# A change to a kernel

A Trainium2 kernel in raw Bass. Each change is traced through the code before it is run; then its result is given, and at the end why.

## The inputs

The reference program's inputs, by name, type and shape:

~~~text
L0_attn_h_t: float32 [8, 1024, 256]
L0_attn_W_DQ: float32 [256, 32]
L0_attn_b_DQ: float32 [32]
L0_attn_W_UQ: float32 [32, 1024]
L0_attn_b_UQ: float32 [1024]
L0_attn_W_DKV: float32 [256, 32]
L0_attn_b_DKV: float32 [32]
L0_attn_W_UK: float32 [32, 1024]
L0_attn_b_UK: float32 [1024]
L0_attn_W_UV: float32 [32, 1024]
L0_attn_b_UV: float32 [1024]
L0_attn_W_QR: float32 [32, 256]
L0_attn_b_QR: float32 [256]
L0_attn_W_KR: float32 [256, 32]
L0_attn_b_KR: float32 [32]
L0_attn_W_O: float32 [1024, 256]
L0_attn_b_O: float32 [256]
L0_ffn_g_info: float32 [12, 2, 256]
L0_ffn_W_qkv: float32 [256, 768]
L0_ffn_W_proj: float32 [256, 256]
L0_ffn_b_proj: float32 [256]
~~~

## The kernel

This version passes the check below. Parts that the changes do not touch are left out, as marked.

~~~python
import concourse.bass as bass
from concourse import mybir
from contextlib import ExitStack
F32 = mybir.dt.float32
F32R = mybir.dt.float32r
ALU = mybir.AluOpType
ACT = mybir.ActivationFunctionType
AX = mybir.AxisListType
B, S, D = 8, 1024, 256
HA, CA, DK = 8, 32, 128
HB, DB, REG = 16, 16, 5
P = 128
NC = S // P
HALF = S // 2
KD = D // P
QA_, QB_ = HA // 4, HB // 4
GA, GB = 2 * QA_, 2 * QB_
GROUPS = GA + GB
BIG = float(2.0 ** 60)
SCALE_A = float((DK + CA) ** -0.5)
SCALE_B = float(DB ** -0.5)
EPS = 1e-5
PART_K, PART_Q = (0, 0, 1), (0, 1, 0)
A_DIMS = 3 * CA
A_MAX_ROWS = A_DIMS + 2
A_ROWS = A_MAX_ROWS + 2 * HA
B_DIMS = 3 * DB
B_MAX_ROWS = B_DIMS + 2
B_ROWS = B_MAX_ROWS + 2
STEPS_A, STEPS_B = GA * NC, GB * NC
STEPS = STEPS_A + STEPS_B
PARTS = 4
STORES = ("cq", "qk0", "kt0", "kb", "qk1", "kt1", "qk2", "qk3")
RING = 4
COS_PARTS = 8
SILENT = ("x", "t", "ln", "root", "inv", "cq", "first", "cosroot", "cos", "draw")
PRIMED = 1
RS_AT, RT_AT, RV_AT, RX_AT = 5, 11, 14, 19
PO_B, PO_A = (45, 47, 53, 55), (13, 14, 15, 16)
QUADS = STEPS_A // 4
PACK = QB_ // 2
ROOT_OPS = 5
def max_units(kind, g):
    return [("m" + kind, g, a, c, kh, e) for c in range(4) for a in range(2) for kh in range(2) for e in range(2)]
def heads_of(kind, g):
    return (g // 2, g % 2) if kind == "a" else (g % QB_, g // QB_)
# ... lines 47 to 71 left out
def pass_jobs():
    extra = []
    for g in range(GA):
        units = max_units("a", g)
        extra += units[:2] + ([("fa", "a", g - 1)] if g else []) + units[2:]
    pairs = [extra[i:i + 2] for i in range(0, len(extra), 2)]
    out = [("t", 0, 0), ("t", 0, 1)]
    for b in range(B):
        jobs = pass_batch(b)
        if b >= 2:
            n = len(pairs) // (B - 2)
            mine = pairs[(b - 2) * n:(b - 1) * n] if b + 1 < B else pairs[(b - 2) * n:]
            if b + 1 == B:
                jobs.insert(len(jobs) - 4, ("fa", "a", GA - 1))
            for i in reversed(range(len(mine))):
                at = 3 + i * (len(jobs) - (4 if b + 1 < B else 10)) // len(mine)
                jobs[at:at] = mine[i]
        out += jobs
    return out
def unit_slots():
    few = {RS_AT, RS_AT + 1, RT_AT, RT_AT + 1, *range(RV_AT, RV_AT + NC // 2), *PO_B}
    counts_a = [4 if k in PO_A else 6 for k in range(STEPS_A)]
    rest = (GROUPS * 4 * NC - sum(counts_a) - 3 * len(few), STEPS_B - len(few))
    counts_b, i = [], 0
    for k in range(STEPS_B):
        counts_b.append(3 if k in few else (i + 1) * rest[0] // rest[1] - i * rest[0] // rest[1])
        i += k not in few
    order = [("a", 2), ("a", 3)] + [("b", g) for g in range(GB)] + [("a", 0), ("a", 1)]
    stream = [u for kind, g in order for u in max_units(kind, g)]
    units, ends, at = [], [[] for _ in range(STEPS)], 0
    for k, n in enumerate(counts_a + counts_b):
        units.append(stream[at:at + n])
        for i in range(at, at + n):
            if i % (4 * NC) == 4 * NC - 1:
                kind, g = order[i // (4 * NC)]
                ends[(k + 1) % STEPS].append(("fa", kind, g))
        at += n
    assert at == len(stream)
    return units, ends
UNITS, FA = unit_slots()
def lay(step, units, fa, sizes, behind):
    i, n = sizes[0], sizes[0] + sizes[1]
    step[0] += units[:i]
    step[1] += units[i:n]
    step[2] = fa + (units[n:] + step[2] if behind else step[2] + units[n:])
def jobs_b(more):
    s = [[[] for _ in range(PARTS)] for _ in range(STEPS_B)]
    s[3][3].append(("dn", QUADS - 1))
    for hf in range(2):
        s[RS_AT + hf][2].append(("rs", hf))
        s[RT_AT + hf][2].append(("rt", hf))
    for c in range(NC):
        s[RV_AT + c // 2][2].append(("rv", c))
    for c, at in enumerate(PO_B):
        s[at][2].append(("po", c))
    for k in range(STEPS_B):
        units = [u for u in UNITS[STEPS_A + k] if more or u[0] == "mb"]
        fa = [j for j in FA[STEPS_A + k] if more or j[1] == "b"]
        registers = RV_AT <= k < RV_AT + NC // 2
        sizes = (2, 0) if registers or (units and units[0][0] == "ma") else (2, 1)
        lay(s[k], units, fa, sizes, registers)
    return s
def jobs_a(first):
    s = [[[] for _ in range(PARTS)] for _ in range(STEPS_A)]
    for i in range(QUADS - 1):
        s[4 * i + 7][3].append(("dn", i))
    if not first:
        for c, at in enumerate(PO_A):
            s[at][2].append(("po", 4 + c))
    for k in range(STEPS_A):
        units = [u for u in UNITS[k] if not first or u[0] == "mb"]
        fa = [j for j in FA[k] if not first or j[1] == "b"]
        sizes = (2, 1) if units and units[0][0] == "ma" else (2, 0) if k in PO_A else (3, 0)
        lay(s[k], units, fa, sizes, False)
    return s
def halves_order(slots):
    out = []
    for step in slots:
        pair, last = [], 1
        for part in step[0:2]:
            last = part[-1][5] if part and part[-1][0] == "mb" else last
            pair.append((1 - last, last))
        out.append(pair)
    return out
def banks(slots):
    out = []
    for k, step in enumerate(slots):
        of = 2 if len(slots) == STEPS_B and RV_AT <= k < RV_AT + NC // 2 else 3
        out += [(j, of) for part in step for j in part if j[0] != "rv" or j[1] == 0]
    return out
def index(jobs, used=(0, 0, 0, 0)):
    used, at, turn = list(used), {}, 0
    for j, of in jobs:
        bank = 2 if j[0] == "rv" else turn % of
        at[j] = bank, used[bank]
        used[bank] += 1
        turn = turn if j[0] == "rv" else bank + 1
    return at, tuple(used)
def less(a, b):
    return tuple(x - y for x, y in zip(a, b))
TAIL = [("po", c) for c in range(4, NC)]
PASS = pass_jobs()
AT_PASS, U_PASS = index([(j, 4) for j in PASS if j[0] not in SILENT])
JOBS_A0, JOBS_A = jobs_a(True), jobs_a(False)
JOBS_B, JOBS_LAST = jobs_b(True), jobs_b(False)
ORDER_B, ORDER_LAST = halves_order(JOBS_B), halves_order(JOBS_LAST)
AT_A0, R0 = index(banks(JOBS_A0), U_PASS)
AT_B, U_B = index(banks(JOBS_B), R0)
AT_A, U_A = index(banks(JOBS_A), U_B)
LOOP = less(U_A, R0)
R1 = tuple(x + (B - 1) * y for x, y in zip(R0, LOOP))
AT_LAST, U_LAST = index(banks(JOBS_LAST), R1)
AT_TAIL, _ = index([(j, 3) for j in TAIL], U_LAST)
class Spot:
    def __init__(self, at, b=None):
        (self.bank, self.fixed), self.b = at, b
    def before(self):
        return self.fixed if self.b is None else self.b * LOOP[self.bank] + self.fixed
    def upto(self):
        return self.fixed + 1 if self.b is None else self.b * LOOP[self.bank] + (self.fixed + 1)
def pass_spot(job):
    return Spot(AT_PASS[job])
def a_spot(n, b, job):
    return Spot(AT_A0[job]) if b is None else Spot(AT_A[job], b)
def b_spot(b, last, job):
    return Spot(AT_LAST[job]) if last else Spot(AT_B[job], b)
def dn_spot(n, i):
    if i + 1 < QUADS:
        return a_spot(n, n - 1 if n else None, ("dn", i))
    return b_spot(n, n + 1 == B, ("dn", i))
def tail_spot(job):
    return Spot(AT_TAIL[job])
class Tally:
    def __init__(self, eng, sem):
        self.eng, self.sem, self.base, self.n = eng, sem, 0, 0
    def link(self, ins):
        self.n += 1
        ins.then_inc(self.sem, 1)
    def settle(self):
        self.eng.wait_ge(self.sem, self.base + self.n)
def build(nc, io, out):
    ctx = ExitStack()
    with ctx:
        program(nc, ctx, io, out)
def program(nc, ctx, io, out):
    def sb(name, shape, dt=F32):
        return ctx.enter_context(nc.sbuf_tensor(name, shape, dt))
    def pb(name, cols):
        return ctx.enter_context(nc.psum_tensor(name, [P, cols], F32))
    def sem(name):
        return ctx.enter_context(nc.semaphore(name))
    def dram(name, shape):
        return nc.dram_tensor(name, shape, F32, kind="Internal").ap()
# ... lines 225 to 237 left out
    with nc.sbuf_tensor("early", [P, 12288], F32) as early_:
        early = early_[:, :]
    KB = sb("KB", [P, QB_ * 2, S], F32R)
    QB = sb("QB", [P, QB_ * 2, S], F32R)
    KA = sb("KA", [P, HA, S], F32R)
    QA = sb("QA", [P, S], F32R)
    PT = sb("PT", [P, 2, 4, HALF])
    PTx = sb("PTx", [P, 2, 4, HALF])
    VB = sb("VB", [P, NC, HB // 2, 3 * DB])
    VA = sb("VA", [P, NC, CA])
    SUM = sb("SUM", [P, 2, 4, HALF])
    DEN = sb("DEN", [P, 2, HALF])
    XR = sb("XR", [P, NC // 2, D])
    OA = sb("OA", [P, QA_, S])
    OB = sb("OB", [P, PACK, S])
    OS = sb("OS", [P, HALF])
    RB = sb("RB", [P, 2, HALF])
    with nc.sbuf_tensor("stg", [P, 2, S], F32) as stg_:
        stg = stg_
    PRT = sb("PRT", [P, NC, P])
    Z = sb("Z", [P, 2 * QB_ * 144], F32R)
    latT = sb("latT", [P, S])
    Wqkv = sb("Wqkv", [P, KD, 3 * D])
    Wlat = sb("Wlat", [P, KD, 96])
    Wp = sb("Wp", [P, PACK, D])
    halves = sb("halves", [P, 2])
    NA = sb("NA", [P, QA_, D])
    Gk = sb("Gk", [97, HA, CA])
    Gb = sb("Gb", [97, HA])
    cst = sb("cst", [P, D])
    ident = sb("ident", [P, P])
    ones32 = sb("ones32", [P, 32])
    bdkv = sb("bdkv", [P, CA])
    blat = sb("blat", [96, 1])
    mx = sb("mx", [P, 2, 16, 2])
    nmx = sb("nmx", [P, 16])
    sh = sb("sh", [16, 2, P])
    RC = sb("RC", [P, 2, 2, 16])
    rmx = sb("rmx", [P, 2])
    ORn = sb("ORn", [P, PACK, 8])
    rt1 = sb("rt1", [P, PACK, 2, 8])
    rt2 = sb("rt2", [P, 2, PACK, 8])
    rvs = sb("rvs", [P, PACK, 2, 8])
    def of_v(c, h):
        q = h // 4
        return VB[:, c, q // 2 * 4 + h % 4, q % 2 * DB:q % 2 * DB + 2 * DB]
    def values_of(c):
        return VB[:, c].rearrange("p h (w d) -> p h w d", w=3)[:, :, 0:3:2, :]
    SR = latT
    Zb = Z[:, :].rearrange("p (i c) -> p i c", c=144)
    o = [0]
    def take(n):
        o[0] += n
        return early[:, o[0] - n:o[0]]
    Lp = take(HA * 97).rearrange("p (h c) -> p h c", h=HA)
    Rp = take(HA * 33).rearrange("p (h c) -> p h c", h=HA)
    KRp = take(HA * 33).rearrange("p (h c) -> p h c", h=HA)
    sel = take(97)
    Wuv = take(HA * CA).rearrange("p (h c) -> p h c", h=HA)
    Wo = take(HA * D).rearrange("p (h c) -> p h c", h=HA)
    buv = take(HA)
    buvb = take(HA * P).rearrange("p (h c) -> p h c", h=HA)
    bo = take(D)
    bp = take(D)
    g_bc = take(D)
    g_sq = take(D)
    wq_x = take(KD * (D + HB)).rearrange("p (k c) -> p k c", k=KD)
    masks = take(4 * 64).rearrange("p (s w c) -> p s w c", s=2, w=2)
    mask_f = take(2 * P).rearrange("p (s c) -> p s c", s=2)
    one_row = take(S)
    zero = take(16)
    NH = B * NC * HB
    n2, dots, root, newton = [take(NH) for _ in range(4)]
    lnb = take(112)
    simT, small = take(B * NC), take(64)
    stats = lnb[:, 0:48].rearrange("p (c s) -> p c s", c=NC)
    mv = [lnb[:, 48 + 16 * i:64 + 16 * i].rearrange("p (c s) -> p c s", c=NC) for i in range(2)]
# ... lines 315 to 323 left out
    O = pb("O", HALF)
    M = [pb(f"M{i}", HALF) for i in range(3)]
    M4 = [M[0], M[1], M[2], O]
    def probs(k):
        return (PT if k % 4 < 2 else PTx)[:, k % 2]
# ... lines 329 to 346 left out
    va_out = [sem(f"va_out{i}") for i in range(2)]
    vb_out = sem("vb_out")
    ld_va = sem("ld_va")
    ld_vb = sem("ld_vb")
    ones_out = sem("ones_out")
    ones_in = sem("ones_in")
    root_in = sem("root_in")
    root_out = sem("root_out")
# ... lines 355 to 369 left out
    rc_in = sem("rc_in")
    rc_done = sem("rc_done")
    rec_out = sem("rec_out")
    rb_in = [sem(f"rb_in{i}") for i in range(2)]
# ... lines 374 to 391 left out
    N_W = 16 * 16
    N_FILL = 7
    NUSE = len(STORES) // RING
    LD_C, LD_A, LD_B, LD_Z = 4 * 16, 3 * 16, 16 * 16, 6 * 16
    def wait_apart(eng, what, count):
        eng.wait_ge(what, count)
        eng.sem_inc(passed, 1)
    def prime(eng, *sems):
        for one in sems:
            eng.sem_inc(one, PRIMED)
    def store_rows(name):
        return {"cq": CA, "kb": HA}.get(name, P)
    def ring_of(b, name):
        f = STORES.index(name)
        return f % RING, 16 * (NUSE * b + f // RING)
    block = ctx.enter_context(nc.Block())
    @block.sync
    def _(sp):
        def ld(dst, src):
            sp.dma_start(dst, src).then_inc(w_in, 16)
        def load_x(b):
            for f in range(2):
                sp.dma_start(xin[:, b % 2, 4 * f:4 * f + 4, :],
                             io["x"][b, f * HALF:(f + 1) * HALF, :].rearrange("(c p) d -> p c d", p=P)
                             ).then_inc(x_in[b % 2], 16)
# ... lines 417 to 443 left out
        def store(b, name):
            buf, base = ring_of(b, name)
            dst = {"cq": cq_d, "kb": kb_d, "kt": kt_d, "qk": qk_d}[name[:2]][b]
            if name[:2] in ("kt", "qk"):
                dst = dst[int(name[2])]
            sp.dma_start(dst.rearrange("t p s -> p t s"), ring[buf][0:store_rows(name)]).then_inc(st_out[buf], 16)
        def stored(b, name):
            buf, base = ring_of(b, name)
            wait_apart(sp, st_out[buf], base + 16)
        def load_c(n):
            for i, part in enumerate(PART_Q):
                sp.dma_start(QA[CA * i:CA * i + CA].bitcast(F32), cq_d[n, part]).then_inc(ld_c, 16)
        def load_kb(n):
            sp.dma_start(KA[A_DIMS:A_MAX_ROWS].bitcast(F32), kb_d[n]).then_inc(ld_c, 16)
        def load_va(n):
            sp.dma_start(VA[:, :, :], va_d[n].rearrange("p (c i) -> p c i", c=NC)).then_inc(ld_va, 16)
        def load_vb(n):
            sp.dma_start(VB[:, :, :, :].rearrange("p c h d -> p (c h d)"), vb_d[n]).then_inc(ld_vb, 16)
        def load_a(n, q):
            for i, part in enumerate(PART_K):
                sp.dma_start(KA[CA * i:CA * i + CA, 4 * q:4 * q + 4].bitcast(F32),
                             kt_d[n, q, part].rearrange("(h i) s -> i h s", i=CA)).then_inc(ld_a[q], 16)
        def load_b(n, q):
            for side, dst, parts in ((0, QB, PART_Q), (1, KB, PART_K)):
                for e in range(2):
                    for i, part in enumerate(parts):
                        src = qk_d[n, q, part, 64 * side:64 * side + 64].rearrange("(a e d) s -> e d a s", a=2, e=2)
                        rows = slice(64 * e + DB * i, 64 * e + DB * i + DB)
                        sp.dma_start(dst[rows, 2 * q:2 * q + 2].bitcast(F32), src[e]).then_inc(ld_b[q], 16)
                    src = mask_rows[1 - side, :, n, :].unsqueeze(1).to_broadcast([2, 2, S])
                    rows = slice(64 * e + B_DIMS, 64 * e + B_MAX_ROWS)
                    sp.dma_start(dst[rows, 2 * q:2 * q + 2].bitcast(F32), src).then_inc(ld_b[q], 16)
# ... lines 476 to 496 left out
        def dens(n, kind, g):
            at = n * GROUPS + (g if kind == "a" else GA + g)
            slot = g % 2
            q, hf = heads_of(kind, g)
            cols = slice(hf * HALF, (hf + 1) * HALF)
            if kind == "a":
                for i in (2 * g, 2 * g + 1):
                    spot = dn_spot(n, i)
                    wait_apart(sp, m_free[spot.bank], spot.upto())
                sp.dma_start(den_d[slot].rearrange("w h s -> h w s"), DEN[0:P:32, :, :]).then_inc(den_out, 16)
                wait_apart(sp, den_out, at * 16 + 16)
                sp.dma_start(RC[:, slot, :, :], den_d[slot].rearrange("w h (r c) -> (h r) w c", c=16)
                             ).then_inc(rc_in, 16)
            else:
                wait_apart(sp, o_free, at + 1)
                src = OS[0:P:32, :] if q % 2 else OB[DB:P:32, q // 2, cols]
                sp.dma_start(den_d[slot, 0], src).then_inc(den_out, 16)
                wait_apart(sp, den_out, at * 16 + 16)
                sp.dma_start(RC[:, slot, 0, :], den_d[slot, 0].rearrange("h (r c) -> (h r) c", c=16)
                             ).then_inc(rc_in, 16)
        def recs(n, kind, g):
            at = n * GROUPS + (g if kind == "a" else GA + g)
            slot = g % 2
            wait_apart(sp, rc_done, at + 1)
            to = rec_d[slot] if kind == "a" else recb_d[slot, :, slot, :]
            sp.dma_start(to.rearrange("h (r c) -> h r c", c=16), RC[:, slot, 0, :]).then_inc(rec_out, 16)
            wait_apart(sp, rec_out, at * 16 + 16)
            if at >= 2:
# ... lines 525 to 530 left out
        def load_residual(b, f):
            wait_apart(sp, out_done, PRIMED + b * 32 + f * 16)
            sp.dma_start(XR[:, :, :], io["x"][b, f * HALF:(f + 1) * HALF, :].rearrange("(c p) d -> p c d", p=P)
                         ).then_inc(xr_in, 16)
        def store_out(b, f, spots):
            for spot in spots:
                wait_apart(sp, m_free[spot.bank], spot.upto())
            sp.dma_start(out[b, f * HALF:(f + 1) * HALF, :].rearrange("(c p) d -> p c d", p=P), XR[:, :, :]
                         ).then_inc(out_done, 16)
        def freed(b, q):
            wait_apart(sp, e_done, b * (2 * STEPS) + 2 * (STEPS_A + NC * (QB_ + q + 1)))
        def load_z(b):
            for q in range(QB_):
                wait_apart(sp, ld_b[q], b * LD_B + LD_B)
            wait_apart(sp, *((z_clear, 1) if b == 0 else (sr_ready, b)))
            for e in range(2):
                lo = 64 * e
                dst = Zb[:, :, 8 * e:8 * e + 8].bitcast(F32)
                src = QB[:, :, 0:8].bitcast(F32)
                sp.dma_start(dst[lo:lo + B_DIMS], src[lo:lo + B_DIMS]).then_inc(z_in, 16)
                for w in range(2):
                    to, of = lo + B_DIMS + w, lo + B_DIMS + 1 - w
                    sp.dma_start(dst[to:to + 1], src[of:of + 1]).then_inc(z_in, 16)
        def passing(j):
            kind = j[0]
# ... lines 556 to 563 left out
                    stored(0, name)
                load_c(0)
                load_a(0, 0)
                load_kb(0)
                load_a(0, 1)
                wait_apart(sp, va_out[0], 16)
                load_va(0)
            elif kind == "cq":
                wait_apart(sp, cq_split, j[1] + 1)
                store(j[1], kind)
            elif kind in STORES and j[2] == 1:
                spot = pass_spot(j)
                wait_apart(sp, m_free[spot.bank], spot.upto())
                store(j[1], kind)
            elif kind == "va":
                b, spot = j[1], pass_spot(j)
                wait_apart(sp, m_free[spot.bank], spot.upto())
                sp.dma_start(va_d[b], VAs[:, b % 2, :]).then_inc(va_out[b % 2], 16)
            elif kind == "v" and j[2] == NC - 1:
                spot = pass_spot(j)
                wait_apart(sp, m_free[spot.bank], spot.upto())
                sp.dma_start(vb_d[j[1]], VB[:, :, :, :].rearrange("p c h d -> p (c h d)")).then_inc(vb_out, 16)
            elif kind == "fa":
                shift(0, "a", j[2], pass_spot(j))
        prime(sp, out_done)
        for j in PASS:
            passing(j)
        def masks_out():
            for f in range(2):
                spot = pass_spot(("mt", f))
                wait_apart(sp, m_free[spot.bank], spot.upto())
            for s in range(2):
                sp.dma_start(mask_d[s], mask_f[:, s, :]).then_inc(mask_out, 16)
            wait_apart(sp, mask_out, 32)
            for e in range(2):
                sp.dma_start(KB[64 * e + B_MAX_ROWS:64 * e + 64, :, :].bitcast(F32),
                             ones_d.unsqueeze(1).to_broadcast([64 - B_MAX_ROWS, 2 * QB_, S])).then_inc(ones_in, 16)
            wait_apart(sp, ones_in, 32)
        def a_steps(n, b, before):
            for k in range(STEPS_A):
                for _, kind, g in FA[k]:
                    if before or kind == "b":
                        shift(n, kind, g, a_spot(n, b, ("fa", kind, g)))
                if not before:
                    if k == 0:
                        for i in range(2):
                            wait_apart(sp, va_out[i], B // 2 * 16)
                        masks_out()
                        load_b(0, 0)
                        wait_apart(sp, vb_out, B * 16)
                        load_vb(0)
                    if k == 8:
                        load_b(0, 1)
                        for i in range(RING):
                            wait_apart(sp, st_out[i], NUSE * B * 16)
                    if k == 16:
                        load_b(0, 2)
                    if k == 24:
                        load_b(0, 3)
                else:
                    if k == 1:
                        dens(b, "b", GB - 1)
                    if k == 5:
                        recs(b, "b", GB - 1)
                    if k == 7:
                        freed(b, 3)
                        load_b(n, 3)
                    if k == 16:
                        wait_apart(sp, pv_done, b * STEPS + STEPS)
                        load_vb(n)
                    if k == 18:
                        store_out(b, 1, [a_spot(n, b, ("po", c)) for c in range(4, NC)])
                if k == 25:
                    load_z(n)
                if k >= NC and k % NC == 4:
                    dens(n, "a", k // NC - 1)
                if k >= NC and k % NC == 7:
                    recs(n, "a", k // NC - 1)
        def b_steps(b, last):
            n = b + 1
            for k in range(STEPS_B):
                for _, kind, g in FA[STEPS_A + k]:
                    if kind == "b":
                        shift(b, "b", g, b_spot(b, last, ("fa", "b", g)))
                    elif not last:
                        shift(n, "a", g, b_spot(b, last, ("fa", "a", g)))
                if k >= NC and k % NC == 1:
                    dens(b, "b", k // NC - 1)
                if k == 2:
                    load_residual(b, 0)
                if k == 4:
                    dens(b, "a", GA - 1)
                if k == 7:
                    recs(b, "a", GA - 1)
                if not last:
                    if k == 10:
                        wait_apart(sp, pv_done, b * STEPS + STEPS_A)
                        load_c(n)
                        load_kb(n)
                        load_va(n)
                    if k == 16:
                        load_a(n, 0)
                    if k == 24:
                        load_a(n, 1)
                    if k > 5 * NC and k % NC == 2:
                        freed(b, k // NC - 5)
                        load_b(n, k // NC - 5)
                if k == 57:
                    store_out(b, 0, [b_spot(b, last, ("po", c)) for c in range(4)])
                if k == 59:
                    load_residual(b, 1)
                if k >= NC and k % NC == 5:
                    recs(b, "b", k // NC - 1)
        a_steps(0, None, False)
        for b in range(B - 1):
            b_steps(b, False)
            a_steps(b + 1, b, True)
        b_steps(B - 1, True)
        dens(B - 1, "b", GB - 1)
        recs(B - 1, "b", GB - 1)
        store_out(B - 1, 1, [tail_spot(("po", c)) for c in range(4, NC)])
        wait_apart(sp, out_done, PRIMED + B * 32)
    @block.gpsimd
    def _(pool):
        nc.gpsimd.memset(ident[:, :], 0.0).then_inc(ident_in, 1)
        pool.wait_ge(ident_in, 1)
        nc.gpsimd.affine_select(out=ident[:, :], in_=ident[:, :], compare_op=ALU.not_equal, fill=1.0, base=0,
                                pattern=[[-1, P]], channel_multiplier=1).then_inc(const_ready, 1)
        fills = [(one_row[:, :], 1.0), (zero[:, :], 0.0), (KA[96:P].bitcast(F32), 0.0), (latT[96:97, :], 1.0),
                 (ones32[:, :], 1.0), (VB[:, :, :, :], 1.0), (QA[96:P, :].bitcast(F32), 1.0)]
        pool.wait_ge(const_ready, 1)
        for i, (where, value) in enumerate(fills):
            nc.gpsimd.memset(where, value).then_inc(filled, 1)
            pool.wait_ge(filled, i + 1)
        def normalise(b):
            i = b % 2
            pool.wait_ge(inv_done, b + 1)
            if b >= 2:
                pool.wait_ge(t_done, 2 * (b - 2) + 2)
            for f in range(2):
                for c in range(4 * f, 4 * f + 4):
                    last = nc.gpsimd.tensor_scalar(xn[:, i, c, :], xin[:, i, c, :], mv[i][:, c, 0:1], rstd[i][:, c:c + 1],
                                                   ALU.subtract, ALU.mult)
                last.then_inc(xn_done, 1)
        def split_cq(b):
            for hf in range(2):
                spot = pass_spot(("lat", b, hf))
                wait_apart(pool, m_free[spot.bank], spot.upto())
            buf, base = ring_of(b, "cq")
            if base:
                pool.wait_ge(st_out[buf], base)
            hi, lo = ring[buf][0:CA, 0, :], ring[buf][0:CA, 1, :]
            nc.gpsimd.tensor_copy(hi.bitcast(F32R), latT[0:CA, :]).then_inc(cq_hi, 1)
            pool.wait_ge(cq_hi, b + 1)
            nc.gpsimd.tensor_tensor(lo.bitcast(F32R), latT[0:CA, :], hi, ALU.subtract).then_inc(cq_split, 1)
        for j in PASS:
            if j[0] == "inv":
                normalise(j[1])
            elif j[0] == "cq":
                split_cq(j[1])
            elif j == ("cos", B - 2, COS_PARTS - 1):
                pool.wait_ge(ext_ready, 1)
                nc.gpsimd.partition_all_reduce(small[:, 8:10], small[:, 0:2], P, bass.bass_isa.ReduceOp.max
                                               ).then_inc(ext_all, 1)
        def add_four(n, i, t):
            k, done = 4 * i + t, n * (3 * QUADS) + 3 * i
            four = SUM[:, i % 2]
            if t == 1:
                if n or i >= 2:
                    spot = dn_spot(n, i - 2) if i >= 2 else dn_spot(n - 1, QUADS - 2 + i)
                    wait_apart(pool, m_full[spot.bank], spot.upto())
            else:
                wait_apart(pool, summed, done + t - 1)
            wait_apart(pool, e_done, n * (2 * STEPS) + (2 * k + 2))
            nc.gpsimd.tensor_tensor(four, probs(k - 1) if t == 1 else four, probs(k), ALU.add).then_inc(summed, 1)
        def residual(b, f):
            part = XR[:, :, :]
            wait_apart(pool, xr_in, b * 32 + f * 16 + 16)
            nc.gpsimd.tensor_tensor(part, part, cst[:, :].unsqueeze(1).to_broadcast([P, 4, D]), ALU.add
                                    ).then_inc(xr_ready, 1)
        def scale(n, kind, g):
            at = n * GROUPS + (g if kind == "a" else GA + g)
            slot = g % 2
            q, hf = heads_of(kind, g)
            cols = slice(hf * HALF, (hf + 1) * HALF)
            wait_apart(pool, rb_in[slot], n * (GROUPS * 8) + ((g if kind == "a" else GA + g) // 2 * 16 + 16))
            wait_apart(pool, o_free, at + 1)
            if kind == "b" and q % 2:
                part, dst = OS[:, :], OB[:, q // 2, cols]
                nc.gpsimd.tensor_tensor(part, part, RB[:, slot, :], ALU.mult).then_inc(scaled, 1)
                wait_apart(pool, scaled, n * 4 + (g // 2 + 1))
                wait_apart(pool, o_done, n * GROUPS + (GA + g))
                nc.gpsimd.tensor_tensor(dst, dst, part, ALU.add).then_inc(o_done, 1)
            else:
                dst = OA[:, q, cols] if kind == "a" else OB[:, q // 2, cols]
                nc.gpsimd.tensor_tensor(dst, dst, RB[:, slot, :], ALU.mult).then_inc(o_done, 1)
        def a_steps(n, b, before):
            for i in range(QUADS):
                add_four(n, i, 1)
                if i % 2 == 0:
                    if i >= 4:
                        scale(n, "a", i // 2 - 2)
                    elif before:
                        scale(b, "b", GB - 2 + i // 2)
                add_four(n, i, 2)
                add_four(n, i, 3)
                if not before and i == 3:
                    pool.wait_ge(st_out[3], NUSE * B * 16)
                    nc.gpsimd.memset(Z[:, :].bitcast(F32), 0.0).then_inc(z_clear, 1)
        def b_steps(b, last):
            n = b + 1
            residual(b, 0)
            for g in range(GB):
                if g < 2:
                    scale(b, "a", GA - 2 + g)
                else:
                    scale(b, "b", g - 2)
            residual(b, 1)
# ... lines 782 to 789 left out
    def _(act):
        def passing(j):
# ... lines 792 to 823 left out
            elif kind == "v":
# ... lines 825 to 828 left out
                elif c == 0:
                    act.wait_ge(vb_out, b * 16)
                act.wait_ge(m_full[spot.bank], spot.upto())
                nc.scalar.activation(values_of(c), M4[spot.bank][:, 0:D].rearrange("p (h w d) -> p h w d", w=2, h=HB // 2),
# ... lines 833 to 842 left out
        act.wait_ge(root_in, 2)
        nc.scalar.activation(small[:, 32:48], small[:, 16:32], ACT.Sqrt).then_inc(root_out, 1)
        for j in PASS[2:]:
            passing(j)
        def exps(n, k, kind):
            step = n * STEPS + k
            if step >= 4:
                act.wait_ge(pv_done, step - 3)
                if 4 <= k < STEPS_A + 4:
                    j = k - 4
                    act.wait_ge(summed, n * (3 * QUADS) + (3 * (j // 4) + max(0, j % 4 - 1) + 1))
            for pair in range(2):
                act.wait_ge(s_full, n * (2 * STEPS) + (2 * k + pair + 1))
                nc.scalar.activation(probs(k)[:, 2 * pair:2 * pair + 2, :],
                                     Sg[pair][:, :].rearrange("p (j s) -> p j s", j=2), ACT.Exp,
                                     scale=SCALE_A if kind == "a" else SCALE_B).then_inc(e_done, 1)
# ... lines 859 to 871 left out
        def take_dens(n, i):
            spot, at = dn_spot(n, i), n * GROUPS + i // 2
            if i % 2 == 0 and (n or i):
                last = at - 1 if i else (n - 1) * GROUPS + (GA - 1)
                act.wait_ge(den_out, last * 16 + 16)
            act.wait_ge(m_full[spot.bank], spot.upto())
            nc.scalar.activation(DEN[:, i % 2, :], M4[spot.bank][:, :], ACT.Copy).then_inc(m_free[spot.bank], 1)
        def a_steps(n, b, before):
            for k in range(STEPS_A):
                exps(n, k, "a")
                if k == 0 and before:
                    take_out(b, "b", GB - 1)
                if k and k % NC == 0:
                    take_out(n, "a", k // NC - 1)
                if k >= 7 and k % 4 == 3:
                    take_dens(n, (k - 7) // 4)
        def b_steps(b, last):
            for k in range(STEPS_B):
# ... lines 890 to 901 left out
                if k == RT_AT - 2:
                    act.wait_ge(sr_ready, b + 1)
                    nc.scalar.activation(SR[:, :], SR[:, :], ACT.Exp, bias=rmx[:, 1:2], scale=SCALE_B
                                         ).then_inc(pr_ready, 1)
                if k in (RT_AT, RT_AT + 1):
# ... lines 907 to 917 left out
    def _(pe):
        mm = nc.tensor.matmul
        def passing(j):
# ... lines 921 to 934 left out
            spot = pass_spot(j)
            if kind in ("ma", "fa", "mt"):
                job(j, spot, 0, None)
                return
# ... lines 939 to 972 left out
        def job(j, spot, n, b, last_batch=False):
# ... lines 974 to 978 left out
            m = M4[spot.bank]
            if kind in ("ma", "mb"):
                _, g, a, c, kh, e = j
                q, hf = heads_of(kind[1], g)
                at = (4 * hf + c) * P
                keys = slice(kh * HALF, (kh + 1) * HALF)
                fresh = a == 0 and c == 0 and kh == 0 and e == 0 and hf == 0
                if kind == "ma":
                    if fresh:
                        pe.wait_ge(ld_a[q], n * LD_A + LD_A)
# ... lines 989 to 991 left out
                else:
# ... lines 993 to 995 left out
                    done = mm(m[:, :], QB[rows, 2 * q + a, at:at + P], KB[rows, 2 * q + a, keys],
                              start=True, stop=True)
            elif kind == "fa":
                pe.wait_ge(nm_ready, n * GROUPS + ((j[2] if j[1] == "a" else GA + j[2]) + 1))
                done = nc.tensor.transpose(m[0:16, 0:P], nmx[:, :], ident[:, :])
# ... lines 1001 to 1045 left out
        def scores(n, k, kind, pair, order=(0, 1)):
            g, c = k // NC, k % NC
            q, hf = heads_of(kind, g)
            qs, ks = slice(hf * HALF, (hf + 1) * HALF), slice(c * P, (c + 1) * P)
            step = k if kind == "a" else STEPS_A + k
            rows_a = A_MAX_ROWS + 8 * (q + 1)
            if c == 0 and pair == 0:
                if kind == "a":
                    pe.wait_ge(sha_in, (n * GA + (g + 1)) * 16)
                else:
                    pe.wait_ge(shb_in, n * (GB * 32) + (g + 1) * 32)
            if not (n == 0 and step == 0):
                pe.wait_ge(e_done, n * (2 * STEPS) + (2 * step + pair - 1))
            for e in order:
                to = Sg[pair][:, e * HALF:(e + 1) * HALF]
# ... lines 1061 to 1066 left out
        def values(n, k, kind):
            g, c = k // NC, k % NC
            q, _ = heads_of(kind, g)
            step = k if kind == "a" else STEPS_A + k
            if c == 0 and not (n == 0 and step == 0):
                pe.wait_ge(o_free, n * GROUPS + step // NC)
            elif c == 0:
                pe.wait_ge(m_free[3], U_PASS[3])
            if step == 0:
                pe.wait_ge(ld_va, n * 16 + 16)
            elif step == STEPS_A:
                pe.wait_ge(ld_vb, n * 16 + 16)
            pe.wait_ge(e_done, n * (2 * STEPS) + (2 * step + 2))
            for jj in range(4):
                lhs = VA[:, c, :] if kind == "a" else of_v(c, 4 * q + jj)
                last = mm(O[32 * jj:32 * jj + 32, :], lhs, probs(step)[:, jj, :], start=(c == 0), stop=(c == NC - 1),
                          skip_group_check=True)
            last.then_inc(pv_done, 1)
        def of_batch(j, n, b):
            own = j[0] in ("mb", "dn", "rs", "rt", "rv", "po") or (j[0] == "fa" and j[1] == "b")
            return b if own else n
        pe.wait_ge(const_ready, 1)
# ... lines 1089 to 1108 left out
        def a_steps(n, b, before):
            slots = JOBS_A if before else JOBS_A0
            def some(k, part):
                for j in slots[k][part]:
                    job(j, a_spot(n, b, j), b if j[0] == "po" else n, b)
            for k in range(STEPS_A):
                some(k, 0)
                scores(n, k, "a", 0)
                some(k, 1)
                scores(n, k, "a", 1)
                some(k, 2)
                if k:
                    values(n, k - 1, "a")
                elif before:
                    values(b, STEPS_B - 1, "b")
                some(k, 3)
# ... lines 1125 to 1127 left out
            def some(k, part):
                for j in slots[k][part]:
                    at = ("rv", 0) if j[0] == "rv" else j
                    job(j, b_spot(b, last, at), of_batch(j, n, b), b, last)
# ... lines 1132 to 1151 left out
    def _(dve):
        v = nc.vector
        own = Tally(dve, chain)
        def inverse(y, x, t, ready=None):
            for link in (lambda: v.reciprocal(y, y),
                         lambda: v.tensor_tensor(t, y, y, ALU.mult),
                         lambda: v.tensor_tensor(t, t, x, ALU.mult),
                         lambda: v.tensor_scalar(t, t, -0.5, 1.5, ALU.mult, ALU.add)):
                own.link(link())
                own.settle()
# ... lines 1162 to 1167 left out
        def measure(b):
            dve.wait_ge(x_in[b % 2], b // 2 * 32 + 32)
            if b >= 2:
                dve.wait_ge(xn_done, 2 * (b - 2) + 2)
            for c in range(NC):
                own.link(v.bn_stats(stats[:, c, :], xin[:, b % 2, c, :]))
            own.settle()
            for c in range(NC):
                own.link(v.bn_aggr(mv[b % 2][:, c, :], stats[:, c, :]))
            own.settle()
            v.tensor_scalar(var, mv[b % 2][:, :, 1], EPS, None, ALU.add).then_inc(root_in, 1)
        def invert_root(b):
            dve.wait_ge(root_out, b + 2 if b else 1)
            inverse(rstd[b % 2], var, tiny, inv_done)
# ... lines 1182 to 1193 left out
        own.settle()
        v.tensor_reduce(small[:, 16:32], g_sq.rearrange("p (h d) -> p h d", d=DB), AX.X, ALU.add).then_inc(root_in, 1)
        dve.wait_ge(root_out, 2)
        inverse(small[:, 32:48], small[:, 16:32], small[:, 48:64])
        own.link(v.tensor_scalar(small[:, 32:48], small[:, 32:48], 1.0 / HB, None, ALU.mult))
        own.settle()
        own.link(v.tensor_tensor(g_sq.rearrange("p (h d) -> p h d", d=DB), g_bc.rearrange("p (h d) -> p h d", d=DB),
                                 small[:, 32:48].unsqueeze(2).to_broadcast([P, HB, DB]), ALU.mult))
        own.settle()
        for k in range(KD):
# ... lines 1204 to 1207 left out
            own.settle()
            own.link(v.tensor_reduce(wq_x[:, k, D:D + HB], g_bc.rearrange("p (h d) -> p h d", d=DB), AX.X, ALU.add))
            own.settle()
        v.tensor_tensor(bo, bo, bp, ALU.add).then_inc(setup_dve, 1)
        dve.wait_ge(setup_pe, 1)
        g = Sg[0][0:97, 0:HALF].rearrange("p (h c) -> p h c", h=HA)
# ... lines 1214 to 1219 left out
        dve.wait_ge(setup_dve, 1)
        v.tensor_tensor(cst[:, :], M[0][:, 0:D], bo, ALU.add).then_inc(setup_dve, 1)
        def cosines(lo, part):
            cols = slice(lo * NC * HB, (lo + 2) * NC * HB)
# ... lines 1224 to 1229 left out
            if part == 0:
                own.link(v.reciprocal(y[:, 0:half], y[:, 0:half]))
            elif part == 1:
                own.link(v.reciprocal(y[:, half:2 * half], y[:, half:2 * half]))
            elif part == 2:
                own.link(v.tensor_tensor(t, y, y, ALU.mult))
            elif part == 3:
                own.link(v.tensor_tensor(t, t, x, ALU.mult))
            elif part == 4:
                own.link(v.tensor_scalar(t, t, -0.5, 1.5, ALU.mult, ALU.add))
            elif part == 5:
                own.link(v.tensor_tensor(y, y, t, ALU.mult))
            elif part == 6:
                own.link(v.tensor_tensor(y, y, dots[:, cols], ALU.mult))
            else:
                own.link(v.tensor_reduce(simT[:, lo * NC:(lo + 2) * NC], y.rearrange("p (c h) -> p c h", h=HB),
                                         AX.X, ALU.add))
                own.settle()
        def extremes():
            sv = simT[:, :].rearrange("p (b c) -> p b c", b=B)
            own.link(v.tensor_copy(sv[0:REG, :, 0], sv[0:REG, :, 1]))
            own.settle()
            own.link(v.tensor_reduce(small[:, 0:1], simT[:, :], AX.X, ALU.max))
            v.tensor_reduce(small[:, 1:2], simT[:, :], AX.X, ALU.min, negate=True).then_inc(ext_ready, 1)
        def draw_masks():
            dve.wait_ge(ext_all, 1)
            own.link(v.tensor_scalar(small[:, 10:11], small[:, 9:10], -1.0, None, ALU.mult))
            own.link(v.tensor_tensor(small[:, 11:12], small[:, 8:9], small[:, 9:10], ALU.add))
            own.settle()
            own.link(v.reciprocal(small[:, 12:13], small[:, 11:12]))
            own.settle()
            own.link(v.tensor_scalar(simT[:, :], simT[:, :], small[:, 10:11], small[:, 12:13], ALU.subtract, ALU.mult))
            own.settle()
            own.link(v.tensor_scalar(masks[:, 0, 0, :], simT[:, :], 0.9, None, ALU.is_gt))
            own.settle()
            pos = masks[:, 0, 0, :]
            own.link(v.tensor_scalar(masks[:, 0, 1, :], pos, -1.0, 1.0, ALU.mult, ALU.add))
            own.link(v.tensor_scalar(masks[:, 1, 0, :], pos, BIG, -BIG, ALU.mult, ALU.add))
            own.link(v.tensor_scalar(masks[:, 1, 1, :], pos, -BIG, None, ALU.mult))
            own.settle()
            for s, w, val in ((0, 0, 0.0), (0, 1, 0.0), (1, 0, 0.0), (1, 1, -BIG)):
                own.link(v.memset(masks[0:REG, s, w, :].rearrange("p (b c) -> p b c", b=B)[:, :, 0], val))
            own.settle()
            v.tensor_copy(small[0:1, 60:61], small[0:1, 11:12]).then_inc(mask_ready, 1)
        lows = [0]
        def passing(j):
# ... lines 1276 to 1284 left out
            elif kind == "draw":
                draw_masks()
            elif kind in ("ma", "fa", "mt"):
                job(j, pass_spot(j), 0, None)
            elif kind == "lat":
# ... lines 1290 to 1295 left out
                dve.wait_ge(m_full[spot.bank], spot.upto())
                v.tensor_scalar(latT[0:96, cols], M4[spot.bank][0:96, :], blat[:, 0:1], None, ALU.add
                                ).then_inc(m_free[spot.bank], 1)
            elif kind in STORES and kind != "cq":
# ... lines 1300 to 1307 left out
            elif kind == "q" and j[2] % 4 == 3:
                _, b, c = j
                spot, at = pass_spot(j), b * (NC * HB) + 16 * (c - 3)
                dve.wait_ge(m_free[spot.bank], spot.upto())
                v.tensor_reduce(n2[:, at:at + 64], sq[c // 4].rearrange("p c (h d) -> p (c h) d", d=DB), AX.X, ALU.add
                                ).then_inc(sim_done, 1)
        def job(j, spot, n, b):
            kind = j[0]
            if kind in ("dn", "rs", "rt") or (kind == "rv" and j[1] + 1 < NC):
                return
            full, free, m = m_full[spot.bank], m_free[spot.bank], M4[spot.bank]
            dve.wait_ge(full, spot.upto())
            if kind in ("ma", "mb"):
                _, g, a, c, kh, e = j
                unit = 8 * a + 4 * e + c if kind == "ma" else 8 * e + 4 * a + c
                v.tensor_reduce(mx[:, g % 2, unit, kh:kh + 1], m[:, :], AX.X, ALU.max).then_inc(free, 1)
                if (a, c, kh, e) == (1, 3, 1, 1):
                    dve.wait_ge(free, spot.upto())
                    v.tensor_reduce(nmx[:, :], mx[:, g % 2], AX.X, ALU.max, negate=True).then_inc(nm_ready, 1)
            elif kind == "fa":
                at = j[2] if j[1] == "a" else GA + j[2]
                if not (n == 0 and at == 0):
                    dve.wait_ge(sh_out, n * (GROUPS * 16) + at * 16)
                own.link(v.tensor_copy(sh[:, 0, :].bitcast(F32R), m[0:16, 0:P]))
                own.settle()
                v.tensor_tensor(sh[:, 1, :].bitcast(F32R), m[0:16, 0:P], sh[:, 0, :], ALU.subtract).then_inc(free, 1)
            elif kind == "mt":
                v.tensor_copy(mask_f[:, j[1], :], m[:, 0:P]).then_inc(free, 1)
            elif kind == "rv":
                v.tensor_copy(rvs[:, :, :, :], m[:, 0:32].rearrange("p (q w r) -> p q w r", q=PACK, w=2)).then_inc(free, 1)
            elif kind == "po":
                c = j[1]
                if c % 4 == 0:
                    dve.wait_ge(xr_ready, n * 2 + (c // 4 + 1))
                v.tensor_tensor(XR[:, c % 4, :], m[:, 0:D], XR[:, c % 4, :], ALU.add).then_inc(free, 1)
        def invert(n, kind, g):
            at = n * GROUPS + (g if kind == "a" else GA + g)
            wait_apart(dve, rc_in, at * 16 + 16)
            of = RC[:, g % 2, 0, :]
            if kind == "a":
                own.link(v.tensor_tensor(of, of, RC[:, g % 2, 1, :], ALU.add))
                own.settle()
            v.reciprocal(of, of).then_inc(rc_done, 1)
        def peak(b, last):
            rs = b_spot(b, last, ("rs", 1))
            dve.wait_ge(m_free[rs.bank], rs.upto())
            own.link(v.tensor_reduce(rmx[:, 0:1], SR[:, :], AX.X, ALU.max))
            own.settle()
            v.tensor_scalar(rmx[:, 1:2], rmx[:, 0:1], -SCALE_B, None, ALU.mult).then_inc(sr_ready, 1)
        def registers(b, last, part):
            if part == 0:
                rv = b_spot(b, last, ("rv", 0))
                dve.wait_ge(m_free[rv.bank], rv.upto())
                for w in range(2):
                    own.link(v.stream_shuffle(rt1[:, :, w, :], rvs[:, :, w, :], [(1 - w) * DB + a % DB for a in range(32)]))
            elif part == 1:
                own.settle()
                own.link(v.reciprocal(rt1[:, :, :, :], rt1[:, :, :, :]))
            elif part == 2:
                own.settle()
                for w in range(2):
                    own.link(v.scalar_tensor_tensor(rt2[:, w], rvs[:, :, w, :], halves[:, w:w + 1], rt1[:, :, w, :],
                                                    ALU.mult, ALU.mult))
            else:
                own.settle()
                v.tensor_tensor(ORn[:, :, :], rt2[:, 0], rt2[:, 1], ALU.add).then_inc(or_ready, 1)
        def fix(b):
            wait_apart(dve, or_ready, b + 1)
            wait_apart(dve, o_done, b * GROUPS + (GA + QB_))
            v.scalar_tensor_tensor(OB[:, :, 0:REG], OB[:, :, 0:REG], 0.5, ORn[:, :, 0:REG], ALU.mult, ALU.add
                                   ).then_inc(reg_fix, 1)
        for j in PASS[2:]:
            passing(j)
        def a_steps(n, b, before):
            slots = JOBS_A if before else JOBS_A0
            for k in range(STEPS_A):
                for j in (j for part in slots[k] for j in part):
                    job(j, a_spot(n, b, j), b if j[0] == "po" else n, b)
                if k == 5 and before:
                    invert(b, "b", GB - 1)
                if k >= 15 and k % NC == 7:
                    invert(n, "a", k // NC - 1)
        def b_steps(b, last):
            n = b + 1
            slots = JOBS_LAST if last else JOBS_B
            for k in range(STEPS_B):
                if k == 44:
                    fix(b)
                for j in (j for part in slots[k] for j in part):
                    own_batch = j[0] in ("mb", "dn", "rs", "rt", "rv", "po") or (j[0] == "fa" and j[1] == "b")
                    job(j, b_spot(b, last, ("rv", 0) if j[0] == "rv" else j), b if own_batch else n, b)
                if k == RS_AT + 3:
                    peak(b, last)
                if 0 <= k - RX_AT < 4:
                    registers(b, last, k - RX_AT)
                if k == 7:
                    invert(b, "a", GA - 1)
# ... lines 1405 to 1413 left out
        own.base, own.n = (B - 1) * per + n0, 0
# ... lines 1415 to 1418 left out
def kernel(**inputs):
# ... lines 1420 to 1426 left out
    L = np.zeros((DK, HA, 97), f32)
    L[:, :, 32:64] = at["W_UK"].reshape(CA, HA, DK).transpose(2, 1, 0)
    L[:, :, 96] = at["b_UK"].reshape(HA, DK).T
    R = np.zeros((DK, HA, 33), f32)
    R[:, :, 0:32] = at["W_UQ"].reshape(CA, HA, DK).transpose(2, 1, 0)
    R[:, :, 32] = at["b_UQ"].reshape(HA, DK).T
    KR = np.zeros((CA, HA, 33), f32)
# ... lines 1434 to 1459 left out
    io = {k: nc.dram_tensor(f"in_{k}", v.shape, mybir.dt.from_np(v.dtype), kind="ExternalInput").ap()
          for k, v in arrays.items()}
    out = nc.dram_tensor("out_0", (B, S, D), F32, kind="ExternalOutput").ap()
# ... lines 1463 to 1466 left out
~~~

## The check

Each version is built for the chip and then run in the instruction-level simulator with its race detector on. The run must end, and the outputs must be finite and agree with the reference within bounds. A version can fail by a data race, a semaphore race, a deadlock, NaN or inf, wrong values, a read of memory that it has not written, or a refusal by the build. The simulator fills memory that was never written with NaN and refuses most reads of bytes that still belong to an earlier tile. The race detector takes semaphore waits and drains, with what follows from them, as order. Queue order serves between TensorE's matmuls and transposes, except in the row-tile case below; on another engine it does not order a compute instruction's write after an earlier compute instruction's read, whatever the distance. It also counts as data races, when nothing orders them, two engines on one PSUM bank and 32-partition quadrant, reads included; two matmuls from different row tiles of one tiling mode into one bank and quadrant; and two Pool instructions in which different Q7 cores both read or both write the same 16 partitions, the cores being counted from each operand's start partition. A wait on an engine's compute instruction covers its earlier compute instructions. Most reads of SBUF or PSUM bytes last written under another tensor's name are refused, padding included.

## Change 1, to the kernel above

~~~diff
--- before.py
+++ after.py
@@ -111,9 +111,9 @@
 UNITS, FA = unit_slots()
 def lay(step, units, fa, sizes, behind):
     i, n = sizes[0], sizes[0] + sizes[1]
-    step[0] += units[:i]
+    step[0] += fa + units[:i]
     step[1] += units[i:n]
-    step[2] = fa + (units[n:] + step[2] if behind else step[2] + units[n:])
+    step[2] = units[n:] + step[2] if behind else step[2] + units[n:]
 def jobs_b(more):
     s = [[[] for _ in range(PARTS)] for _ in range(STEPS_B)]
     s[3][3].append(("dn", QUADS - 1))
@@ -128,7 +128,7 @@
         units = [u for u in UNITS[STEPS_A + k] if more or u[0] == "mb"]
         fa = [j for j in FA[STEPS_A + k] if more or j[1] == "b"]
         registers = RV_AT <= k < RV_AT + NC // 2
-        sizes = (2, 0) if registers or (units and units[0][0] == "ma") else (2, 1)
+        sizes = (2, 0) if registers else (3, 0) if units and units[0][0] == "ma" else (2, 1)
         lay(s[k], units, fa, sizes, registers)
     return s
 def jobs_a(first):
@@ -273,6 +273,7 @@
     nmx = sb("nmx", [P, 16])
     sh = sb("sh", [16, 2, P])
     RC = sb("RC", [P, 2, 2, 16])
+    RS = sb("RS", [P, 16])
     rmx = sb("rmx", [P, 2])
     ORn = sb("ORn", [P, PACK, 8])
     rt1 = sb("rt1", [P, PACK, 2, 8])
@@ -598,7 +599,6 @@
             for e in range(2):
                 sp.dma_start(KB[64 * e + B_MAX_ROWS:64 * e + 64, :, :].bitcast(F32),
                              ones_d.unsqueeze(1).to_broadcast([64 - B_MAX_ROWS, 2 * QB_, S])).then_inc(ones_in, 16)
-            wait_apart(sp, ones_in, 32)
         def a_steps(n, b, before):
             for k in range(STEPS_A):
                 for _, kind, g in FA[k]:
@@ -610,16 +610,17 @@
                             wait_apart(sp, va_out[i], B // 2 * 16)
                         masks_out()
                         load_b(0, 0)
-                        wait_apart(sp, vb_out, B * 16)
-                        load_vb(0)
-                    if k == 8:
                         load_b(0, 1)
                         for i in range(RING):
                             wait_apart(sp, st_out[i], NUSE * B * 16)
+                        wait_apart(sp, ones_in, 32)
+                    if k == 13:
+                        load_b(0, 2)
                     if k == 16:
-                        load_b(0, 2)
+                        load_b(0, 3)
                     if k == 24:
-                        load_b(0, 3)
+                        wait_apart(sp, vb_out, B * 16)
+                        load_vb(0)
                 else:
                     if k == 1:
                         dens(b, "b", GB - 1)
@@ -661,9 +662,9 @@
                         load_c(n)
                         load_kb(n)
                         load_va(n)
-                    if k == 16:
+                    if k == 14:
                         load_a(n, 0)
-                    if k == 24:
+                    if k == 22:
                         load_a(n, 1)
                     if k > 5 * NC and k % NC == 2:
                         freed(b, k // NC - 5)
@@ -725,6 +726,7 @@
                 pool.wait_ge(ext_ready, 1)
                 nc.gpsimd.partition_all_reduce(small[:, 8:10], small[:, 0:2], P, bass.bass_isa.ReduceOp.max
                                                ).then_inc(ext_all, 1)
+                nc.gpsimd.memset(rmx[:, :], 0.0)
         def add_four(n, i, t):
             k, done = 4 * i + t, n * (3 * QUADS) + 3 * i
             four = SUM[:, i % 2]
@@ -1345,9 +1347,9 @@
             wait_apart(dve, rc_in, at * 16 + 16)
             of = RC[:, g % 2, 0, :]
             if kind == "a":
-                own.link(v.tensor_tensor(of, of, RC[:, g % 2, 1, :], ALU.add))
+                own.link(v.tensor_reduce(RS[:, :], RC[:, g % 2].rearrange("p w c -> p c w"), AX.X, ALU.add))
                 own.settle()
-            v.reciprocal(of, of).then_inc(rc_done, 1)
+            v.reciprocal(of, RS[:, :] if kind == "a" else of).then_inc(rc_done, 1)
         def peak(b, last):
             rs = b_spot(b, last, ("rs", 1))
             dve.wait_ge(m_free[rs.bank], rs.upto())
~~~

### Trace

1. The hunks, in order.
   - `lay`: `fa` jobs move from the front of part 2 to the front of part 0. This touches M-bank numbering and the `m_full`/`m_free` counts.
   - `jobs_b`: in `ma` steps `sizes` goes from (2,0) to (3,0).
   - `RS` is added, [P,16] F32, 64 bytes per partition.
   - `masks_out`: `wait_apart(sp, ones_in, 32)` is removed.
   - First `a_steps` on SP: `load_b(0,1)`, the `st_out` waits and the `ones_in` wait now run at k=0; `load_b(0,2)` at 13, `load_b(0,3)` at 16, the `vb_out` wait and `load_vb(0)` at 24.
   - `b_steps` on SP: `load_a(n,0)` 16 to 14, `load_a(n,1)` 24 to 22.
   - Pool: `memset(rmx)` with no increment.
   - `invert`: `tensor_reduce` into `RS`, then `reciprocal(of, RS)`.

2. Space. KB, QB and KA take 98304 bytes; QA, PT and PTx reach 135168; VB, VA and SUM 164864; DEN, XR, OA, OB, OS and RB 195584; PRT, Z and latT 208384; Wqkv, Wlat, Wp, halves and NA 219400; Gk through RC 223852; RS 223916; the last five small ones 224372. 224 KiB is 229376. The unchanged part is already above 208 KiB in a version that builds, so that scratch is not taken in full. What lines 225-237 add is left out. Growth of 64 bytes against about 5000 gives no sign of an overflow.

3. Where do the `fa` jobs fall? `counts_a` sums to 4*4+28*6=184, so b steps hold 200. b0 ends at unit 96: 94 are laid through step 16 and 100 through 17, so its `fa` is at 18. In b steps b3 ends at local 8 (step 2, `fa` at 3), b4 at 40 (step 12, `fa` at 13), b5 at 72 (step 23, `fa` at 24), b6 `fa` at 34, b7 `fa` at 44, and a1 ends at step 63 with `fa` at FA[0]. The last unit is always in step k-1, so `fa` at part 0 of k still follows it on PE.

4. Does PE hang on `nm_ready` at part 0? DVE issues the `nmx` reduction inside the unit's job in step k-1, before that step's `invert`, `peak` or `registers`. At FA[0] PE waits before `scores(n,0)` for DVE's step 63 units, whose matmuls PE has already issued. There is no cycle.

5. Step 44 now puts `fa` plus three `ma` jobs into part 0, four jobs over three banks, so PE needs DVE to free a bank before `scores(44,0)`. DVE first runs `fix(b)`, waiting `o_done` for `GA + QB_`, which needs b group 3: SP `dens` at k=33 and `recs` at 37, from PE values issued by step 32. Nothing in that chain needs step 44. At step 16 of an a phase, `invert(n,"a",0)` sits at DVE step 15; it needs `dn` 1 (PE step 11), ACT `take_dens` at k=11 and SP `dens` at k=12. All are earlier. ACT's code for `rs` is left out.

6. Bank numbering. PE, DVE, ACT and SP all read `AT_*`, built by `index(banks(...))` from the same slots; LOOP and R1 are recomputed. Steps 14 to 17 keep `of` = 2, and `rv` holds bank 2 from step 14 part 2 to step 17 part 2; no `fa` lands there, and part 0 jobs of those steps use banks 0 and 1. `halves_order` reads `part[-1]`, tested for "mb" before index 5 counts, so an `fa` alone in part 0 is harmless.

7. Buffers around `fa`: `nmx` is rewritten a group later. DVE's `fa` job waits `m_full` of the transpose, which orders the PE read before it. `sh` still waits `sh_out`, and the preceding shift lies several steps back. The destinations in `shift` are left out, but SP still issues it at the same step after `m_free` of `fa`.

8. Can an `mb` unit now read KB before `ones_in`? The ones go to rows 64e+50 to 64e+63; `load_b` writes 64e to 64e+49, so the two sets of DMAs are disjoint. The row slice of `mb` is left out. The printed loads fill QB only to row 49 of each half, so an `mb` reading further would meet bytes of `early` in QB[:,0:4] at its first unit (step 10), before any b shift (step 18). The passing version excludes that. Scores wait `shb_in`, raised by DMAs that SP issues from step 18 on, after its `ones_in` wait at k=0. FA[0] is kind a and is skipped in the first pass. The order stands.

9. `load_b(0,1)` at k=0 writes KB[:,2:4] (floats 2048-4095 of `early`) and QB[:,2:4] (floats 10240-12287: newton, lnb, simT, small). Readers are setup, DVE, ACT and Pool work before the `mt` copies, and SP waits `m_free` of both `mt`. Between k=0 and k=8 the old SP code had only the `vb_out` and `ones_in` waits, whose DMAs do not touch these QB bytes and write disjoint KB partitions. The source `qk_d[0,1]` is stored from ring 0; Pool waits `st_out[0]` ≥ 32 before `cq` of batch 1 and SP then waits `cq_split`. Closed by `wait_apart(sp, cq_split, j[1] + 1)`.

10. `load_b(0,2)` and `(0,3)` follow the `st_out` waits, which now stand earlier, so any ring storage under QB is drained. Other aliases in lines 315-323 are left out. `mb` needs q1 at step 17, q2 at 22 and q3 at 28, each gated by PE. `load_z(0)` at k=25 waits all four `ld_b`, all issued by k=16. No hang.

11. `load_vb(0)` at k=24: the first printed reader is `values` at STEPS_A, under `pe.wait_ge(ld_vb, n * 16 + 16)`. The `vb_out` wait travels with it, so reload and store stay ordered.

12. `load_a` at 14 and 22 overwrites KA. SP waited at k=10 for `pv_done` ≥ b*STEPS+STEPS_A, which covers all a scores and earlier PE units. `ma` of a0 begins at step 43 under `ld_a`.

13. Pool `memset(rmx)` against DVE `peak(0)`: later Pool adds raise `summed`; ACT waits it in `exps` before `take_dens` frees the `dn` bank; SP waits that, then raises `rc_in`, which DVE waits in `invert(0,"a",0)`. The write is ordered before `peak`, and its zeros are overwritten before ACT reads column 1. The all-reduce before it touches `small`, not `rmx`.

14. `invert`: RC[:, slot] is [P,2,16], rearranged to [P,16,2]; the X sum gives [P,16], equal to the old add. `own.settle()` orders RS before `reciprocal`, which the Trainium skill on VectorE requires, since its DRAIN does not make a same-engine read-after-write safe. Is RS rewritten while an older `reciprocal` reads it? The next a `invert` waits `rc_in`, whose DMA SP issues in `dens(g+1)` after `recs(g)` waited `rc_done`. Tally counts stay the same: one link in place of one link.

15. Weighing: no fault is found. The riskiest access is KB's ones rows after the relocated wait, closed by `wait_apart(sp, ones_in, 32)` at k=0 ahead of every b shift. Residual risk lies in the left-out lines of `shift`, of ACT's `b_steps`, and of the aliases. The forecast is a pass.

Verdict before the run: it passes the check (chance of passing: 86 in 100).

### Result

The version passed the check. It also gave the right result on a Trainium2 chip.

## Why change 1 passed

A near version failed with a data race:

~~~text
RaceCondition: Single-core race (core 0)
WRITE(QB) without proper synchronization with prior op READ(early) which is Pool instruction #90, but this WRITE is only synchronized with Pool instructions through #88. The current op is SDMA packets on HWDGE queue of SP (qSPDynamicHW) engines 0,1,2,3,4,5,6,7,8,9,10,11,12,13,14,15 (#170 on engine 0).
Prior Instruction I-3802 :  PL TensorTensor out=[dt.float32@early_set+12149:[[12288, 128], [1, 4]]] in=[dt.float32@early_set+12145:[[12288, 128], [1, 4]], dt.float32@early_set+12145:[[12288, 128], [1, 4]]] op=AluOpType.add 
[cut]
~~~

From that version to this one:

~~~diff
--- before.py
+++ after.py
@@ -727,5 +727,5 @@
                 nc.gpsimd.partition_all_reduce(small[:, 8:10], small[:, 0:2], P, bass.bass_isa.ReduceOp.max
                                                ).then_inc(ext_all, 1)
-                nc.gpsimd.tensor_tensor(small[:, 20:24], small[:, 16:20], small[:, 16:20], ALU.add)
+                nc.gpsimd.memset(rmx[:, :], 0.0)
         def add_four(n, i, t):
             k, done = 4 * i + t, n * (3 * QUADS) + 3 * i
~~~

The easiest place to break is the added Pool instruction, because it raises no semaphore. Here it is `nc.gpsimd.memset(rmx[:, :], 0.0)`. `rmx` is a tensor of its own, outside the bytes shared by `early` and `QB`. Its next user is `peak(0)` on DVE. Later Pool adds raise `summed`, ACT waits on that before `take_dens`, and SP's `rc_in` carries the order to DVE's `invert`, ahead of `peak`.

The near version had `nc.gpsimd.tensor_tensor(small[:, 20:24], small[:, 16:20], small[:, 16:20], ALU.add)` in the same place. The message gives its read at `early_set+12145`. `KB` covers floats 0 to 8191 of that storage, so this is float 3953 of `QB`, in `QB[:, 3]`. `load_b(0, 1)` writes `QB[:, 2:4]`; it is likely the write meant, as the message names only `QB` and the SP queue. The write was synchronised with Pool through #88, and the read is #90. No increment stood on the add, and SP waited on no later Pool instruction before the load.

The deciding rule comes from the message and the check: a DMA write over bytes that Pool read needs a wait covering that read. The passing version has no such read after the all-reduce.

The trace in hindsight. The forecast was right. Step 13 decided it: it follows the memset of `rmx` through `summed`, `m_free` and `rc_in` to `peak`, and notes that the all-reduce before it "touches `small`, not `rmx`". Step 9 places `small` under the load's target, which is where the near version raced. No step's conclusion is false. The list in step 9 is incomplete: floats 10240 to 10928 hold the tail of `root`, which it leaves out. Step 8 (the `mb` row slice), step 10 (other aliases, ring storage) and step 7 (the `shift` destinations) rested on left-out lines. The pass settles those doubts for the simulator, along with the space question of step 2, and the chip run gave the right result. Step 15 ranked the ones rows above the unsignalled Pool instruction.

To carry over. When a compute instruction without an increment is added to an engine just before its storage is reloaded under another name, check which bytes it touches and whether the reloading queue waits on that instruction or a later compute instruction or drain of its engine.
